# A change to a kernel

A Trainium2 kernel in Tile for eight cores. Each change is traced through the code before it is run; then its result is given, and at the end why.

## The inputs

From the reference program:

~~~python
kernel_name = 'mk_xattn_ffn_d1_seqx_r4_87dd29'
~~~

The reference program's inputs, by name, type and shape, before any split over the cores:

~~~text
x: bfloat16 [4, 512, 512]
ctx_1024: bfloat16 [4, 512, 256]
L0_xattn_in_proj_w: bfloat16 [512, 256]
L0_xattn_conv_w: bfloat16 [512, 4]
L0_xattn_conv_b: bfloat16 [512]
L0_xattn_x_proj_w: bfloat16 [48, 512]
L0_xattn_dt_proj_w: bfloat16 [512, 16]
L0_xattn_dt_proj_b: bfloat16 [512]
L0_xattn_A_log: bfloat16 [512, 16]
L0_xattn_D: bfloat16 [512]
L0_ffn_w_gate: bfloat16 [2048, 512]
L0_ffn_w_up: bfloat16 [2048, 512]
L0_ffn_w_down: bfloat16 [512, 2048]
L0_ffn_ln_weight: bfloat16 [2048]
~~~

## The kernel

This version passes the check below.

~~~python
from concourse import bass, mybir
BF = mybir.dt.bfloat16
F16 = mybir.dt.float16
F32 = mybir.dt.float32
ACT = mybir.ActivationFunctionType
OP = mybir.AluOpType
AX = mybir.AxisListType
RND = 1536.0
FLOOR = 1e-5 * 1e-5 ** 0.5
GROUP = [list(range(8))]
CH = [(0, 256), (256, 128), (384, 128)]
def input_shard_spec():
    full = ("core_a", "core_b", "hbm")
    return {
        "ctx_1024": (("core_b", "hbm"), None, None),
        "L0_xattn_dt_proj_w": ("core_a", None),
        "L0_xattn_dt_proj_b": ("core_a",),
        "L0_xattn_A_log": ("core_a", None),
        "L0_xattn_D": ("core_a",),
        "L0_ffn_w_gate": (full, None),
        "L0_ffn_w_up": (full, None),
        "L0_ffn_w_down": (None, full),
    }
def kernel(tc, ins, outs):
    nc = tc.nc
    out = outs[0]
    x, ctx = ins["x"], ins["ctx_1024"]
    wi_d, cw_d, cb_d = ins["L0_xattn_in_proj_w"], ins["L0_xattn_conv_w"], ins["L0_xattn_conv_b"]
    xpw_d = ins["L0_xattn_x_proj_w"]
    dtw_d, dtb_d = ins["L0_xattn_dt_proj_w"], ins["L0_xattn_dt_proj_b"]
    al_d, D_d = ins["L0_xattn_A_log"], ins["L0_xattn_D"]
    wg_d, wu_d, wd_d, lnw_d = (ins["L0_ffn_w_gate"], ins["L0_ffn_w_up"],
                               ins["L0_ffn_w_down"], ins["L0_ffn_ln_weight"])
    V, S, G, T, SP = nc.vector, nc.scalar, nc.gpsimd, nc.tensor, nc.sync
    with tc.sbuf_pool(name="sb", bufs=1) as sb, \
         tc.sbuf_pool(name="wk", bufs=2) as wk, \
         tc.sbuf_pool(name="stp", bufs=3) as stp, \
         tc.psum_pool(name="pd", bufs=2) as pd, \
         tc.psum_pool(name="py", bufs=1) as py, \
         tc.psum_pool(name="ps", bufs=3) as ps, \
         tc.manual_schedule():
        def psum(shape, dtype=F32):
            return ps.tile(shape, dtype, name="ps_t", tag="ps_t")
        def psum2(shape):
            return pd.tile(shape, F32, name="dB", tag="dB")
        def const(shape, dtype, name, tag=None):
            return sb.tile(shape, dtype, name=name, tag=tag or name)
        wsg = const([128, 8, 3], F32, "wsg")
        wallA = const([128, 8, 2048], BF, "wallA")
        wallB = const([128, 8, 1024], BF, "wallB")
        yzr = [const([128, 2, 8, Lc // 8], BF, f"yzr{i}") for i, (_, Lc) in enumerate(CH)]
        gat = [const([128, 4096 if Lc == 256 else 2048], BF, f"gat{i}") for i, (_, Lc) in enumerate(CH)]
        collective = tc.collective(replica_groups=GROUP, sems=9,
                                   shared_outs=[wsg[:], wallA[:], wallB[:]] + [t[:] for t in yzr + gat])
        cc = collective.__enter__()
        sems = iter(cc.sems)
        def exchange(dst, src, **pattern):
            sem = next(sems)
            inc = cc.remote_dma_broadcast_einops(dst, src, remote_sem=sem, **pattern)
            cc.wait_inc(sem, inc, acquire=[dst])
        warm = const([128, 512], BF, "warm", "t_warm")
        V.memset(warm[:], 0.0)
        ctxn = const([128, 4, 256], BF, "ctxn", "t_h1")
        cr = ctx[0, :, :].rearrange("(c p) d -> p c d", p=128)
        S.dma_start(out=ctxn[:, 0:2, :], in_=cr[:, 0:2, :])
        pid = SP.partition_id()
        own = SP.snap((pid // 4) * 256)
        oth = SP.snap(256 - (pid // 4) * 256)
        zro = SP.snap((pid % 4) * 512 + (pid // 4) * 256)
        wi = const([128, 4, 256], BF, "wi", "t_hl1")
        cw = const([128, 4, 4], BF, "cw")
        cb = const([128, 4], BF, "cb")
        xpw = const([48, 512], BF, "xpw")
        wraw = const([128, 3, 1024], BF, "wraw", "t_x1")
        halves = ((0, own), (1, oth))
        def load(eng, dst, src, off):
            eng.dma_start(out=dst, in_=src[bass.ds(off, 256), :].rearrange("(c p) d -> p c d", p=128))
        for hh, off in halves:
            load(SP, wi[:, 2 * hh:2 * hh + 2, :], wi_d, off)
            load(SP, cw[:, 2 * hh:2 * hh + 2, :], cw_d, off)
        S.dma_start(out=ctxn[:, 2:4, :], in_=cr[:, 2:4, :])
        for hh, off in halves:
            SP.dma_start(out=cb[:, 2 * hh:2 * hh + 2],
                         in_=cb_d[bass.ds(off, 256)].rearrange("(c p) -> p c", p=128))
        zx = const([128, 2, 512], BF, "zx", "t_lnf")
        xflat = x[:, :, :].rearrange("b s d -> (b s) d")
        SP.dma_start(out=zx[:], in_=xflat[bass.ds(zro, 256), :].rearrange("(c p) d -> p c d", p=128))
        for hh, off in halves:
            SP.dma_start(out=xpw[:, 256 * hh:256 * hh + 256], in_=xpw_d[:, bass.ds(off, 256)])
        for m, (w_d, c) in enumerate(((wg_d, 2), (wu_d, 2), (wd_d, 4))):
            SP.dma_start(out=wraw[:, m, :].rearrange("p (c d) -> p c d", c=c),
                         in_=w_d[:, :].rearrange("(c p) d -> p c d", p=128))
        dtw = const([128, 2, 16], BF, "dtw")
        al = const([128, 2, 16], BF, "al")
        Dv = const([128, 2], BF, "Dv")
        dtT = const([33, 2, 128], BF, "dtT")
        V.memset(dtT[:], 0.0)
        ones = const([128, 128], BF, "ones")
        onesf = const([128, 128], F32, "onesf")
        idb = const([128, 128], BF, "idb")
        nid = const([128, 128], BF, "nid")
        idh = const([128, 128], F16, "idh")
        swp = const([128, 128], F32, "swp")
        G.memset(ones[:], 1.0)
        def diag(dst, src, base=0):
            G.affine_select(out=dst, in_=src, pattern=[[-1, 128]], compare_op=OP.is_equal,
                            fill=0.0, base=base, channel_multiplier=1)
        diag(idb[:], ones[:])
        G.dma_start(out=dtw[:], in_=dtw_d[:, :].rearrange("(c p) r -> p c r", p=128))
        G.dma_start(out=dtT[32:33, :, :], in_=dtb_d[:].rearrange("(o c p) -> o c p", o=1, c=2))
        dcw = const([128, 16, 128], BF, "dcw", "t_h0")
        cwf = cw[:].rearrange("p a b -> p (a b)")
        for hh in range(2):
            G.affine_select(out=dcw[:, 8 * hh:8 * hh + 8, :],
                            in_=cwf[:, 8 * hh:8 * hh + 8].unsqueeze(2).broadcast_to([128, 8, 128]),
                            pattern=[[0, 8], [-1, 128]], compare_op=OP.is_equal,
                            fill=0.0, base=0, channel_multiplier=1)
        G.dma_start(out=al[:], in_=al_d[:, :].rearrange("(c p) r -> p c r", p=128))
        G.dma_start(out=Dv[:], in_=D_d[:].rearrange("(c p) -> p c", p=128))
        xd = const([33, 512], BF, "xd")
        G.memset(xd[32:33, :], 1.0)
        G.memset(onesf[:], 1.0)
        mhalf = const([128, 4], F32, "mhalf")
        G.memset(mhalf[:], -0.5)
        phalf = const([128, 1], F32, "phalf")
        G.memset(phalf[:], 0.5)
        idf = const([128, 128], F32, "idf")
        diag(idf[:], onesf[:])
        G.affine_select(out=swp[:, 0:64], in_=onesf[:, 0:64], pattern=[[-1, 64]], compare_op=OP.is_equal,
                        fill=0.0, base=-64, channel_multiplier=1)
        G.affine_select(out=swp[:, 64:128], in_=onesf[:, 0:64], pattern=[[-1, 64]], compare_op=OP.is_equal,
                        fill=0.0, base=0, channel_multiplier=1)
        dD = const([128, 2, 128], BF, "dD")
        G.affine_select(out=dD[:], in_=Dv[:].unsqueeze(2).broadcast_to([128, 2, 128]),
                        pattern=[[0, 2], [-1, 128]], compare_op=OP.is_equal,
                        fill=0.0, base=0, channel_multiplier=1)
        G.tensor_copy(idh[:], idb[:])
        G.tensor_scalar(nid[:], idb[:], -1.0, None, OP.mult)
        pair = const([128, 128], F32, "pair")
        G.tensor_copy(pair[:], idb[:])
        G.tensor_tensor(out=pair[:], in0=pair[:], in1=swp[:], op=OP.add)
        dA0 = [const([128, 4, 256], BF, f"dAr{i}") for i in range(3)]
        dA1 = const([128, 2, 2, 16, 128], BF, "dA1")
        for t in dA0:
            V.memset(t[:, :, 0:1], 0.0)
        for c in range(2):
            V.memset(dA1[:, c, :, :, 0:1], 0.0)
        def filler(ap, n):
            for _ in range(n):
                T.matmul(ap, lhsT=warm[:, 0:128], rhs=warm[:, 0:ap.shape[-1]], start=True, stop=True,
                         skip_group_check=True)
        S.preload_act_table_set("silu_and_others")
        ctxT = const([128, 2, 512], BF, "ctxT", "t_hq1")
        wiT = const([128, 2, 512], BF, "wiT", "t_hqT1")
        pw = psum([128, 512])
        filler(pw[:], 7)
        def transpose_pair(dst, src, base, evac):
            pt = psum([128, 2, 2, 128], BF)
            for dc in range(2):
                for k in range(2):
                    T.transpose(pt[:, dc, k, :], src[:, base + k, dc * 128:dc * 128 + 128], idb[:])
            evac(dst[:, :, base * 128:base * 128 + 256], pt[:].rearrange("p a b c -> p a (b c)"))
        cbf = const([128, 4], F32, "cbf")
        xs = const([128, 4, 516], BF, "xs", "t_hqT0")
        V.memset(xs[:, :, 0:4], 0.0)
        u = const([128, 4, 512], BF, "u")
        def in_proj(c0, et, fill=0):
            p1 = psum([128, 256])
            filler(p1[:], fill)
            for dc in range(2):
                T.matmul(p1[:], lhsT=wiT[:, dc, et * 128:et * 128 + 128],
                         rhs=ctxT[:, dc, c0:c0 + 256], start=dc == 0, stop=dc == 1)
            V.tensor_copy(xs[:, et, 4 + c0:260 + c0], p1[:])
        nconv = [0]
        def conv(c0, et, fill=0):
            nconv[0] += 1
            if nconv[0] % 3:
                p2 = psum2([128, 1, 256])[:, 0, :]
            else:
                p2 = py.tile([128, 2, 256], F32, name="ypt")[:, 0, :]
            filler(p2, fill)
            for j in range(4):
                T.matmul(p2, lhsT=dcw[:, et * 4 + j, :],
                         rhs=xs[:, et, 1 + j + c0:257 + j + c0], start=j == 0, stop=j == 3)
            S.activation(out=u[:, et, c0:c0 + 256], in_=p2, func=ACT.Silu, bias=cbf[:, et:et + 1])
        zst = const([128, 2, 6], F32, "zst")
        zmv = const([128, 2, 2], F32, "zmv")
        zrs = const([128, 2], F32, "zrs")
        zve = const([128, 2], F32, "zve")
        znb = const([128, 2], F32, "znb")
        sz = const([128, 2, 512], BF, "sz")
        def z_silu(et):
            S.activation(out=sz[:, et, :], in_=zx[:, et, :], func=ACT.Silu, scale=zrs[:, et:et + 1],
                         bias=znb[:, et:et + 1])
        transpose_pair(ctxT, ctxn, 0, V.tensor_copy)
        transpose_pair(wiT, wi, 0, S.copy)
        in_proj(0, 0, 3)
        in_proj(0, 1)
        transpose_pair(wiT, wi, 2, S.copy)
        transpose_pair(ctxT, ctxn, 2, V.tensor_copy)
        V.tensor_copy(cbf[:], cb[:])
        conv(0, 0)
        in_proj(0, 2)
        conv(0, 1)
        in_proj(0, 3)
        in_proj(256, 0)
        conv(0, 2)
        in_proj(256, 1)
        conv(0, 3)
        in_proj(256, 2)
        xpT = const([128, 4, 48], BF, "xpT")
        pt = psum([128, 4, 48], BF)
        for et in range(4):
            T.transpose(pt[:, et, :], xpw[:, et * 128:et * 128 + 128], idb[:48, :48])
        V.tensor_copy(xpT[:, :, 0:16], pt[:, :, 0:16])
        V.tensor_copy(xpT[:, :, 16:32], pt[:, :, 32:48])
        V.tensor_copy(xpT[:, :, 32:48], pt[:, :, 16:32])
        conv(256, 0)
        in_proj(256, 3)
        for et in range(2):
            V.bn_stats(out=zst[:, et, :], in_=zx[:, et, :])
        conv(256, 1)
        pt = psum([16, 2, 128], BF)
        for et in range(2):
            T.transpose(pt[:, et, :], dtw[:, et, :], idb[:])
        V.tensor_copy(dtT[0:16, :, :], pt[:])
        for et in range(2):
            V.bn_aggr(out=zmv[:, et, :], in_=zst[:, et, :])
        BTq = const([128, 4, 16, 4], BF, "BTq")
        dgB = [const([128, 2, 16, 128], BF, f"dgB{i}", f"t_dgB{i}") for i in range(2)]
        Cd = nc.dram_tensor("Cd", [16, 512], BF)
        Cb = const([128, 16, 512], BF, "Cb")
        delta = const([128, 2, 512], BF, "delta")
        du = const([128, 2, 512], BF, "du")
        duT = const([128, 4, 256], BF, "duT")
        def x_proj(c0):
            p1 = psum([32, 256])
            for et in range(4):
                T.matmul(p1[:], lhsT=xpT[:, et, 0:32], rhs=u[:, et, c0:c0 + 256], start=et == 0, stop=et == 3)
            V.tensor_copy(xd[0:32, c0:c0 + 256], p1[:])
            SP.dma_start(out=Cd[:, c0:c0 + 256], in_=xd[16:32, c0:c0 + 256])
            for g in range(4 if c0 == 0 else 2):
                n = 4 if c0 == 0 else 8
                SP.dma_start(out=Cb[:, g * n:g * n + n, c0:c0 + 256],
                             in_=Cd[g * n:g * n + n, c0:c0 + 256].unsqueeze(0).broadcast_to([128, n, 256]))
        def b_proj(c0):
            p2 = psum([128, 2, 16])
            for k in range(2):
                lc = c0 // 128 + k
                for et in range(4):
                    T.matmul(p2[:, k, :], lhsT=u[:, et, lc * 128:lc * 128 + 128], rhs=xpT[:, et, 32:48],
                             start=et == 0, stop=et == 3)
            lc = c0 // 128
            V.tensor_copy(BTq[:, lc:lc + 2, :, :], p2[:].unsqueeze(3).broadcast_to([128, 2, 16, 4]))
        def diag_B_vector(lc):
            V.tensor_tensor(out=dgB[lc // 2][:, lc % 2, :, :].rearrange("p n (a b) -> p n a b", b=4),
                            in0=idb[:].rearrange("p (a b) -> p a b", b=4).unsqueeze(1).broadcast_to([128, 16, 32, 4]),
                            in1=BTq[:, lc, :, :].unsqueeze(2).broadcast_to([128, 16, 32, 4]), op=OP.mult)
        def diag_B_pool(lc):
            G.affine_select(out=dgB[lc // 2][:, lc % 2, :, :], in_=BTq[:, lc, :, 0:1].broadcast_to([128, 16, 128]),
                            pattern=[[0, 16], [-1, 128]], compare_op=OP.is_equal,
                            fill=0.0, base=0, channel_multiplier=1)
        def dt_matmul(c0, et):
            p3 = psum([128, 256])
            T.matmul(p3[:], lhsT=dtT[:, et, :], rhs=xd[:, c0:c0 + 256], start=True, stop=True)
            return p3
        sm = [const([128, 256], F32, f"sm{i}") for i in range(2)]
        def softplus(c0, et, p3):
            S.activation(out=sm[et][:], in_=p3[:], func=ACT.Exp)
            S.activation(out=sm[et][:], in_=sm[et][:], func=ACT.Ln, bias=1.0)
            V.scalar_tensor_tensor(out=delta[:, et, c0:c0 + 256], in0=sm[et][:], scalar=80.0,
                                   in1=p3[:], op0=OP.min, op1=OP.max)
            V.tensor_tensor(out=du[:, et, c0:c0 + 256], in0=delta[:, et, c0:c0 + 256],
                            in1=u[:, et, c0:c0 + 256], op=OP.mult)
        def du_transpose(c0, et, evac):
            lc = c0 // 128
            p4 = psum([128, 2, 128], BF)
            for k in range(2):
                T.transpose(p4[:, k, :], du[:, et, (lc + k) * 128:(lc + k) * 128 + 128], idb[:])
            evac(duT[:, lc:lc + 2, et * 128:et * 128 + 128], p4[:])
        wst = const([128, 3], F32, "wst")
        def w_abs(m):
            V.tensor_reduce(out=wst[:, m:m + 1], in_=wraw[:, m, :], axis=AX.X, op=OP.add, apply_absolute_value=True)
        x_proj(0)
        V.tensor_scalar(zve[:], zmv[:, :, 1], 1e-5, None, OP.add)
        G.tensor_tensor(out=zrs[:], in0=zve[:], in1=mhalf[:, 0:2], op=OP.pow)
        conv(256, 2)
        b_proj(0)
        diag_B_pool(1)
        p3 = dt_matmul(0, 0)
        conv(256, 3)
        for et in range(2):
            V.scalar_tensor_tensor(out=znb[:, et:et + 1], in0=zmv[:, et, 0:1], scalar=-1.0, in1=zrs[:, et:et + 1],
                                   op0=OP.mult, op1=OP.mult)
        diag_B_vector(0)
        z_silu(0)
        z_silu(1)
        S.preload_act_table_set("natural_log_exp_and_others")
        Aneg = const([128, 2, 16], F32, "Aneg")
        b_proj(256)
        diag_B_pool(2)
        S.activation(out=Aneg[:], in_=al[:], func=ACT.Exp)
        w_abs(0)
        V.tensor_scalar(Aneg[:], Aneg[:], -1.0, None, OP.mult)
        softplus(0, 0, p3)
        du_transpose(0, 0, V.tensor_copy)
        p3 = dt_matmul(0, 1)
        diag_B_pool(3)
        xr = []
        for ci, (c0, Lc) in enumerate(CH):
            nr = Lc // 8
            t = const([128, 512], BF, f"xr{ci}", "t_warm" if ci == 3 else None)
            if nr < 32:
                G.memset(t[:], 0.0)
            for b in range(4):
                SP.dma_start(out=t[b * nr:b * nr + nr, :],
                             in_=x[b, c0:c0 + Lc, :].rearrange("(l r) d -> l r d", r=8)[:, bass.ds(pid, 1), :])
            xr.append(t)
        lnf = const([128, 1024], BF, "lnf", "t_lnf")
        for h in range(2):
            SP.dma_start(out=lnf[h * 64:h * 64 + 64, :],
                         in_=lnw_d[h * 1024:h * 1024 + 1024].partition_broadcast(64))
        wmean = const([128, 3], F32, "wmean")
        wth = const([128, 2, 3], F32, "wth")
        wpos = const([128, 3, 1024], BF, "wpos", "t_hl0")
        wneg = const([128, 3, 1024], BF, "wneg", "t_hq0")
        wsA = const([128, 2, 1024], BF, "wsA", "t_hh2")
        wsB = const([128, 1024], BF, "wsB", "t_hq2")
        def w_stats():
            p1 = psum([128, 24])
            T.matmul(p1[:], lhsT=onesf[:], rhs=wsg[:].rearrange("p r f -> p (r f)"), start=True, stop=True)
            V.tensor_reduce(out=wmean[:], in_=p1[:].rearrange("p (r f) -> p f r", f=3), axis=AX.X, op=OP.add)
            V.tensor_scalar(wmean[:], wmean[:], 1.0 / 1048576.0, 1e-5, OP.mult, OP.max)
            V.tensor_scalar(wth[:, 0, :], wmean[:], 0.5, None, OP.mult)
            V.tensor_scalar(wth[:, 1, :], wmean[:], -0.5, None, OP.mult)
        def w_tern(m):
            V.tensor_scalar(wpos[:, m, :], wraw[:, m, :], wth[:, 0, m:m + 1], None, OP.is_gt)
            V.tensor_scalar(wneg[:, m, :], wraw[:, m, :], wth[:, 1, m:m + 1], None, OP.is_lt)
        def w_send(m, half):
            pw = psum([128, 4, 128])
            for q in range(4):
                if m < 2:
                    c = (q % 2) * 512 + (half * 2 + q // 2) * 128
                else:
                    c = q * 256 + half * 128
                T.matmul(pw[:, q, :], lhsT=wpos[:, m, c:c + 128], rhs=idb[:], start=True, stop=False)
                T.matmul(pw[:, q, :], lhsT=wneg[:, m, c:c + 128], rhs=nid[:], start=False, stop=True)
            dst = wsA[:, m, half * 512:half * 512 + 512] if m < 2 else wsB[:, half * 512:half * 512 + 512]
            S.copy(dst, pw[:].rearrange("p a b -> p (a b)"))
        def w_gather(m):
            if m == 1:
                exchange(wallA[:], wsA[:].rearrange("p a b -> p (a b)"), repeat="R p f -> S p R f")
            else:
                exchange(wallB[:], wsB[:], repeat="R p f -> S p R f")
        dAc = const([128, 2, 2, 16], F32, "dAc")
        carry = const([128, 2, 2, 16], BF, "carry")
        last = const([128, 2, 2, 16], BF, "last")
        steps = [(0, et, g, 4) for et in range(2) for g in range(4)]
        steps += [(c, et, g, 8) for c in (1, 2) for et in range(2) for g in range(2)]
        dB, st, pr, ypt = {}, {}, {}, {}
        yz = [const([128, 8, 2, Lc // 8], BF, f"yz{i}") for i, (_, Lc) in enumerate(CH)]
        def make_dB(i, fill=1):
            c, et, g, n = steps[i]
            c0, Lc = CH[c]
            t = dB[i] = psum2([128, n, Lc])
            hn = n // 2
            filler(t[:, 0:hn, :].rearrange("p a b -> p (a b)"), fill)
            for k in range(2):
                n0 = g * n + k * hn
                bank = t[:, k * hn:k * hn + hn, :]
                if c > 0:
                    T.matmul(bank[:, :, 0], lhsT=idb[:], rhs=carry[:, c - 1, et, n0:n0 + hn], start=True, stop=False,
                             skip_group_check=True)
                nl = Lc // 128
                for l in range(nl):
                    L = c0 // 128 + l
                    T.matmul(bank[:, :, l * 128:l * 128 + 128], lhsT=duT[:, L, et * 128:et * 128 + 128],
                             rhs=dgB[L // 2][:, L % 2, n0:n0 + hn, :], start=c == 0 and l == 0, stop=l == nl - 1,
                             skip_group_check=True)
        def make_dA0(i):
            c, et, g, n = steps[i]
            a = dA0[i % 3]
            for k in range(n):
                S.activation(out=a[:, k, 1:256], in_=delta[:, et, 1:256], func=ACT.Exp,
                             scale=Aneg[:, et, g * n + k:g * n + k + 1])
        def make_dA1(et, n0, n1):
            for k in range(n0, n1):
                S.activation(out=dA1[:, :, et, k, 1:128],
                             in_=delta[:, et, 256:512].rearrange("p (c l) -> p c l", c=2)[:, :, 1:128],
                             func=ACT.Exp, scale=Aneg[:, et, k:k + 1])
        def make_dAc():
            for c in range(2):
                l = 256 + 128 * c
                V.tensor_tensor(out=dAc[:, c, :, :], in0=Aneg[:],
                                in1=delta[:, :, l:l + 1].broadcast_to([128, 2, 16]), op=OP.mult)
            S.activation(out=dAc[:], in_=dAc[:], func=ACT.Exp)
        def scan(i):
            c, et, g, n = steps[i]
            Lc = CH[c][1]
            a = dA0[i % 3][:] if c == 0 else dA1[:, c - 1, et, g * n:g * n + n, :]
            s = st[i] = stp.tile([128, n, Lc], BF, name="st")
            V.tensor_tensor_scan(out=s[:].rearrange("p a b -> p (a b)"),
                                 data0=a.rearrange("p a b -> p (a b)"),
                                 data1=dB[i][:].rearrange("p a b -> p (a b)"),
                                 initial=0.0, op0=OP.mult, op1=OP.add)
        def keep_last(i):
            c, et, g, n = steps[i]
            if c < 2:
                V.tensor_copy(last[:, c, et, g * n:g * n + n], st[i][:, :, CH[c][1] - 1])
        def make_carry(c, et):
            V.tensor_tensor(out=carry[:, c, et, :], in0=last[:, c, et, :], in1=dAc[:, c, et, :], op=OP.mult)
        def times_C(i, eng):
            c, et, g, n = steps[i]
            c0, Lc = CH[c]
            p = pr[i] = wk.tile([128, n, Lc], BF, name="pr")
            eng.tensor_tensor(out=p[:], in0=st[i][:], in1=Cb[:, g * n:g * n + n, c0:c0 + Lc], op=OP.mult)
        def reduce_n(i):
            c, et, g, n = steps[i]
            c0, Lc = CH[c]
            if g == 0 and et == 0:
                ypt[c] = py.tile([128, 2, 256], F32, name="ypt")
            y = ypt[c][:, et, 0:Lc]
            if g == 0:
                T.matmul(y, lhsT=dD[:, et, :], rhs=u[:, et, c0:c0 + Lc], start=True, stop=False)
            last = (g + 1) * n == 16
            for k in range(n):
                T.matmul(y, lhsT=idb[:], rhs=pr[i][:, k, :], start=False, stop=last and k == n - 1)
        def gate(c, et):
            c0, Lc = CH[c]
            V.tensor_tensor(out=yz[c][:, :, et, :], in0=ypt[c][:, et, 0:Lc].rearrange("p (l s) -> p s l", s=8),
                            in1=sz[:, et, c0:c0 + Lc].rearrange("p (l s) -> p s l", s=8), op=OP.mult)
        def send_y(c):
            exchange(yzr[c][:], yz[c][:], rearrange="R p S t l -> S p t R l")
        class Ffn:
            def __init__(self, c):
                self.c, self.nr = c, CH[c][1] // 8
                self.fold = self.nr == 16
                self.W = 1024 if self.fold else 2048
                f = str(c)
                self.s = const([128, 32], F32, "fs" + f)
                self.t = const([128, 12], F32, "ft" + f)
                if c == 0:
                    self.h = const([128, 2048], BF, "h0", "t_h0")
                    self.hl = const([128, 3072], BF, "hl0", "t_hl0")
                    self.hq = const([128, 3072], F16, "hq0", "t_hq0")
                    self.hqT = const([128, 16, 129], BF, "hqT0", "t_hqT0")
                elif c == 1:
                    self.h = const([128, 1024], BF, "h1", "t_h1")
                    self.hl = const([128, 1024], BF, "hl1", "t_hl1")
                    self.hq = const([128, 1024], F16, "hq1", "t_hq1")
                    self.hqT = const([128, 8, 128], BF, "hqT1", "t_hqT1")
                else:
                    hh = const([128, 2, 1024], BF, "hh2", "t_hh2")
                    self.h, self.hl = hh[:, 0, :], hh[:, 1, :]
                    self.hq = const([128, 1024], F16, "hq2", "t_hq2")
                    self.hqT = const([128, 8, 128], BF, "hqT2", "u")
                self.x1 = x1s[:, c, :]
                self.ln = lnf if self.fold else lnw
            def k(self, a, b=None):
                return self.s[:, a:a + 1 if b is None else b]
            def x_rows(self, two):
                c, nr = self.c, self.nr
                if two:
                    t = psum2([128, 2, 512])
                    self.px = [t[:, 0, :], t[:, 1, :]]
                else:
                    self.px = [psum([128, 512])[:]]
                M = 4 * nr
                for p in self.px:
                    for d in range(2 if self.fold else 1):
                        o = p[d * M:d * M + M, :]
                        T.matmul(o, lhsT=idb[:, :M], rhs=xr[c][:], start=True, stop=False, skip_group_check=True)
                        for h in range(2):
                            for t in range(2):
                                e0 = (h * 2 + t) * 128
                                T.matmul(o[:, e0:e0 + 128],
                                         lhsT=yzr[c][:, t, 4 * h:4 * h + 4, :].rearrange("p b l -> p (b l)"),
                                         rhs=idb[:], start=False, stop=h == 1 and t == 1, skip_group_check=True)
                S.activation(out=self.x1, in_=self.px[-1], func=ACT.Identity, accum_out=self.t[:, 0:1])
            def x_max(self):
                k = self.k
                V.tensor_reduce(out=k(1), in_=self.px[0], axis=AX.X, op=OP.max)
                V.tensor_reduce(out=k(2), in_=self.px[0], axis=AX.X, op=OP.min)
            def x_quant(self, quant):
                k, x1 = self.k, self.x1
                V.tensor_scalar(k(3), self.t[:, 0:1], -1.0 / 512.0, None, OP.mult)
                V.scalar_tensor_tensor(out=k(5), in0=k(2), scalar=-1.0, in1=k(3), op0=OP.mult, op1=OP.subtract)
                V.scalar_tensor_tensor(out=k(6), in0=k(1), scalar=k(3), in1=k(5), op0=OP.add, op1=OP.max)
                V.tensor_scalar(k(7), k(6), FLOOR, 1.0 / 127.0, OP.max, OP.mult)
                V.reciprocal(k(8), k(7))
                V.tensor_scalar(k(9), k(3), k(8), RND, OP.mult, OP.add)
                self.xq = wk.tile([128, 512], F16, name="xq")
                if quant is V:
                    V.tensor_scalar(self.xq[:], x1, k(8), k(9), OP.mult, OP.add)
                else:
                    S.activation(out=self.xq[:], in_=x1, func=ACT.Identity, scale=k(8), bias=k(9))
                sq = const([128, 512], BF, "sq", "xpw")
                S.activation(out=sq[:], in_=x1, func=ACT.Square, bias=k(3), accum_out=self.t[:, 1:2])
            def x_trans(self, evac):
                pt = psum([128, 4, 128], F16)
                for q in range(4):
                    T.transpose(pt[:, q, :], self.xq[:, q * 128:q * 128 + 128], idh[:])
                self.xqT = wk.tile([128, 4, 128], BF, name="xqT")
                if evac is V:
                    V.tensor_scalar(self.xqT[:], pt[:], -RND, None, OP.add)
                else:
                    S.activation(out=self.xqT[:], in_=pt[:], func=ACT.Copy, bias=-RND)
            def x_scale(self):
                k = self.k
                V.tensor_scalar(k(11), self.t[:, 1:2], 1.0 / 512.0, 1e-5, OP.mult, OP.add)
                G.tensor_tensor(out=k(12), in0=k(11), in1=mhalf[:, 0:1], op=OP.pow)
            def x_scale2(self):
                k = self.k
                V.tensor_scalar(k(13, 15), wmean[:, 0:2], k(7), k(12), OP.mult, OP.mult)
                V.tensor_scalar(k(15), k(14), k(14), 1e6, OP.mult, OP.mult)
                V.reciprocal(k(16), k(15))
            def gate_up(self, j, both, tile):
                for m in both:
                    o = tile[m]
                    for q in range(4):
                        sl = slice(m * 1024 + q * 256, m * 1024 + q * 256 + 256)
                        if self.fold:
                            for d in range(2):
                                r = d * 4 + 2 * j
                                T.matmul(o[d * 64:d * 64 + 64, :], lhsT=self.xqT[:, q, d * 64:d * 64 + 64],
                                         rhs=wallA[:, r:r + 2, sl], start=q == 0, stop=q == 3)
                        else:
                            T.matmul(o, lhsT=self.xqT[:, q, :], rhs=wallA[:, 2 * j:2 * j + 2, sl],
                                     start=q == 0, stop=q == 3)
            def glu_act(self, j, tile, evac):
                sl = slice(j * 512, j * 512 + 512)
                S.activation(out=self.hl[:, sl], in_=tile[0], func=ACT.Silu, scale=self.k(13))
                if evac:
                    S.copy(self.h[:, sl], tile[1])
                self.up = self.h[:, sl] if evac else tile[1]
            def glu_mul(self, j, mul, up):
                sl = slice(j * 512, j * 512 + 512)
                V.tensor_tensor(out=self.h[:, sl], in0=up, in1=self.hl[:, sl], op=OP.mult)
                sq = const([128, 512], BF, "sq", "xpw")
                S.activation(out=sq[:], in_=self.h[:, sl], func=ACT.Square, accum_out=self.t[:, 4 + j:5 + j])
                mul.tensor_tensor(out=self.hl[:, sl], in0=self.h[:, sl], in1=self.ln[:, sl], op=OP.mult)
            def glu_max(self, j):
                k = self.k
                sl = slice(j * 512, j * 512 + 512)
                V.tensor_reduce(out=k(17), in_=self.hl[:, sl], axis=AX.X, op=OP.max, apply_absolute_value=True)
                if j == 0:
                    V.tensor_scalar(k(21), k(17), 1.0 / 127.0, None, OP.mult)
                else:
                    V.scalar_tensor_tensor(out=k(21 + j), in0=k(17), scalar=1.0 / 127.0, in1=k(20 + j),
                                           op0=OP.mult, op1=OP.max)
            def h_stats(self):
                k = self.k
                nj = self.W // 512
                pt = psum([128, 2])
                for j in range(nj):
                    T.matmul(pt[:, 0:1], lhsT=pair[:] if self.fold else idf[:], rhs=self.t[:, 4 + j:5 + j],
                             start=j == 0, stop=j == nj - 1)
                V.tensor_scalar(k(27), pt[:, 0:1], 1.0 / 2048.0, k(16), OP.mult, OP.add)
                G.tensor_tensor(out=self.t[:, 8:9], in0=k(27), in1=phalf[:, 0:1], op=OP.pow)
                G.tensor_tensor(out=self.t[:, 9:10], in0=k(27), in1=mhalf[:, 0:1], op=OP.pow)
            def h_quant(self):
                k = self.k
                nj = self.W // 512
                m = k(20 + nj)
                if self.fold:
                    pt = psum([128, 2])
                    T.matmul(pt[:, 0:1], lhsT=swp[:], rhs=m, start=True, stop=True)
                    V.tensor_tensor(out=k(25), in0=m, in1=pt[:, 0:1], op=OP.max)
                    m = k(25)
                V.scalar_tensor_tensor(out=k(26), in0=self.t[:, 8:9], scalar=1e-5 / 127.0, in1=m,
                                       op0=OP.mult, op1=OP.max)
                V.reciprocal(k(28), k(26))
                n = self.W // 2
                for p in range(2):
                    V.tensor_scalar(self.hq[:, p * n:p * n + n], self.hl[:, p * n:p * n + n], k(28), RND, OP.mult, OP.add)
                V.tensor_scalar(k(30), k(26), wmean[:, 2:3], self.t[:, 9:10], OP.mult, OP.mult)
            def h_trans(self, q4, evac):
                pt = psum([128, 4, 128], F16)
                for q in range(4):
                    c = (q4 * 4 + q) * 128
                    T.transpose(pt[:, q, :], self.hq[:, c:c + 128], idh[:])
                o = self.hqT[:, q4 * 4:q4 * 4 + 4, 0:128]
                if evac is V:
                    V.tensor_scalar(o, pt[:], -RND, None, OP.add)
                else:
                    S.activation(out=o, in_=pt[:], func=ACT.Copy, bias=-RND)
            def down(self):
                if self.fold:
                    po = self.po = psum([128, 256])
                    for q in range(16):
                        d, kk = (q % 2), q // 2
                        r = d * 8 + kk
                        for ch in range(2):
                            T.matmul(po[ch * 64:ch * 64 + 64, :], lhsT=self.hqT[:, kk, d * 64:d * 64 + 64],
                                     rhs=wallB[:, r // 2, (r % 2) * 512 + ch * 256:(r % 2) * 512 + ch * 256 + 256],
                                     start=q == 0, stop=q == 15)
                else:
                    po = self.po = psum([128, 512])
                    for r in range(16):
                        T.matmul(po[:], lhsT=self.hqT[:, r, 0:128],
                                 rhs=wallB[:, r // 2, (r % 2) * 512:(r % 2) * 512 + 512],
                                 start=r == 0, stop=r == 15)
            def finish(self):
                k, c, nr = self.k, self.c, self.nr
                c0, Lc = CH[c]
                if self.fold:
                    ot = wk.tile([128, 256], BF, name="ot")
                    for d in range(2):
                        sl = slice(d * 64, d * 64 + 64)
                        V.scalar_tensor_tensor(out=ot[sl, :], in0=self.po[sl, :], scalar=self.s[sl, 30:31],
                                               in1=self.x1[sl, d * 256:d * 256 + 256], op0=OP.mult, op1=OP.add)
                else:
                    ot = wk.tile([128, 512], BF, name="ot")
                    V.scalar_tensor_tensor(out=ot[:], in0=self.po[:], scalar=k(30), in1=self.x1,
                                           op0=OP.mult, op1=OP.add)
                exchange(gat[c][:].rearrange("p (r f) -> p r f", r=8), ot[:], repeat="R p f -> S p R f")
                for d in range(2 if self.fold else 1):
                    cs = slice(d * 256, d * 256 + 256) if self.fold else slice(0, 512)
                    for b in range(4):
                        p0 = d * 64 + b * nr
                        (S if c == 2 and d == 0 else SP).dma_start(
                            out=out[b, c0:c0 + Lc, cs].rearrange("(l r) d -> l r d", r=8),
                            in_=gat[c][p0:p0 + nr, :].rearrange("l (r f) -> l r f", r=8))
        F = [None] * 3
        x1s = None
        def body(i, pool=True, fill=1):
            if i + 1 < len(steps) and i + 1 not in dB:
                make_dB(i + 1, fill)
            scan(i)
            if i > 0:
                keep_last(i - 1)
            times_C(i, G if pool else V)
            if i > 0:
                reduce_n(i - 1)
        make_dA0(0)
        make_dB(0)
        softplus(0, 1, p3)
        make_dA0(1)
        x_proj(256)
        du_transpose(0, 1, V.tensor_copy)
        body(0, fill=2)
        w_abs(1)
        p3 = dt_matmul(256, 0)
        p4 = dt_matmul(256, 1)
        make_dA0(2)
        softplus(256, 0, p3)
        softplus(256, 1, p4)
        body(1, fill=2)
        w_abs(2)
        exchange(wsg[:], wst[:], repeat="R p f -> S p R f")
        du_transpose(256, 0, V.tensor_copy)
        du_transpose(256, 1, V.tensor_copy)
        make_dAc()
        make_dA0(3)
        body(2, fill=2)
        make_dA0(4)
        w_stats()
        w_tern(0)
        w_send(0, 0)
        w_send(0, 1)
        body(3, fill=2)
        make_dA0(5)
        w_tern(1)
        w_send(1, 0)
        w_send(1, 1)
        body(4)
        make_dA0(6)
        w_gather(1)
        body(5)
        make_carry(0, 0)
        make_dA0(7)
        w_tern(2)
        w_send(2, 0)
        w_send(2, 1)
        body(6)
        gate(0, 0)
        make_dA1(0, 0, 8)
        body(7, pool=False)
        make_dA1(0, 8, 16)
        lnw = const([128, 4096], BF, "lnw", "t_dgB0")
        body(8)
        gate(0, 1)
        send_y(0)
        w_gather(2)
        make_carry(0, 1)
        make_dA1(1, 0, 8)
        x1s = const([128, 3, 512], F32, "x1s", "t_x1")
        F[0] = Ffn(0)
        body(9)
        SP.dma_start(out=lnw[:, 0:2048], in_=lnw_d[:].partition_broadcast(128))
        F[0].x_rows(False)
        make_dA1(1, 8, 16)
        F[0].x_max()
        body(10)
        make_carry(1, 0)
        F[0].x_quant(S)
        S.preload_act_table_set("silu_and_others")
        F[0].x_scale()
        body(11, fill=0)
        gate(1, 0)
        F[0].x_trans(S)
        def gu(f, j, evac, pool=False):
            if pool:
                t = psum2([128, 2, 512])
                t0 = [t[:, 0, :], t[:, 1, :]]
            else:
                t0 = [psum([128, 512])[:] for _ in range(2)]
            F[f].gate_up(j, (0, 1), t0)
            F[f].glu_act(j, t0, evac)
            return F[f].up
        F[0].x_scale2()
        up0 = gu(0, 0, True)
        body(12, fill=0)
        make_carry(1, 1)
        F[0].glu_mul(0, V, up0)
        up1 = gu(0, 1, True)
        gate(1, 1)
        send_y(1)
        F[1] = Ffn(1)
        body(13, fill=0)
        F[0].glu_mul(1, V, up1)
        up2 = gu(0, 2, True)
        F[0].glu_max(0)
        F[1].x_rows(False)
        body(14, fill=0)
        F[0].glu_mul(2, V, up2)
        F[1].x_max()
        gate(2, 0)
        F[1].x_quant(S)
        up3 = gu(0, 3, True)
        F[1].x_scale()
        body(15, pool=False)
        reduce_n(15)
        F[0].glu_mul(3, G, up3)
        F[1].x_trans(S)
        F[1].x_scale2()
        F[0].glu_max(1)
        gate(2, 1)
        send_y(2)
        F[2] = Ffn(2)
        up0 = gu(1, 0, False, True)
        F[0].glu_max(2)
        F[1].glu_mul(0, G, up0)
        F[0].glu_max(3)
        up1 = gu(1, 1, False, True)
        F[2].x_rows(False)
        F[2].x_max()
        F[0].h_stats()
        F[2].x_quant(V)
        F[1].glu_mul(1, G, up1)
        F[0].h_quant()
        F[2].x_trans(V)
        F[2].x_scale()
        F[0].h_trans(0, S)
        F[0].h_trans(1, S)
        F[2].x_scale2()
        up0 = gu(2, 0, False, True)
        F[0].h_trans(2, S)
        F[0].h_trans(3, V)
        F[1].glu_max(0)
        F[1].glu_max(1)
        up1 = gu(2, 1, False, True)
        F[2].glu_mul(0, V, up0)
        F[0].down()
        F[2].glu_max(0)
        F[1].h_stats()
        F[2].glu_mul(1, V, up1)
        F[1].h_quant()
        F[2].glu_max(1)
        F[2].h_stats()
        F[2].h_quant()
        F[0].finish()
        for q in range(2):
            F[1].h_trans(q, S if q % 2 else V)
        F[1].down()
        for q in range(2):
            F[2].h_trans(q, S if q % 2 else V)
        F[2].down()
        F[1].finish()
        F[2].finish()
        collective.__exit__(None, None, None)
~~~

## The check

Each version is built for the chip and then run in the instruction-level simulator with its race detector on. The run must end, and the outputs must be finite and agree with the reference within bounds. A version can fail by a data race, a semaphore race, a deadlock, NaN or inf, wrong values, a read of memory that it has not written, or a refusal by the build. The simulator fills memory that was never written with NaN and refuses most reads of bytes that still belong to an earlier tile. Tile gives a tile its slot at its first write; tiles of one tag take their slots in the order in which the code first writes them, while other ready work may be reordered; a deadlock over slots is found when the kernel is built.

## Change 1, to the kernel above

~~~diff
--- before.py
+++ after.py
@@ -558,7 +558,7 @@
                 V.tensor_scalar(k(27), pt[:, 0:1], 1.0 / 2048.0, k(16), OP.mult, OP.add)
                 G.tensor_tensor(out=self.t[:, 8:9], in0=k(27), in1=phalf[:, 0:1], op=OP.pow)
                 G.tensor_tensor(out=self.t[:, 9:10], in0=k(27), in1=mhalf[:, 0:1], op=OP.pow)
-            def h_quant(self):
+            def h_scale(self):
                 k = self.k
                 nj = self.W // 512
                 m = k(20 + nj)
@@ -570,6 +570,8 @@
                 V.scalar_tensor_tensor(out=k(26), in0=self.t[:, 8:9], scalar=1e-5 / 127.0, in1=m,
                                        op0=OP.mult, op1=OP.max)
                 V.reciprocal(k(28), k(26))
+            def h_quant(self):
+                k = self.k
                 n = self.W // 2
                 for p in range(2):
                     V.tensor_scalar(self.hq[:, p * n:p * n + n], self.hl[:, p * n:p * n + n], k(28), RND, OP.mult, OP.add)
@@ -645,15 +647,15 @@
         make_dA0(2)
         softplus(256, 0, p3)
         softplus(256, 1, p4)
+        make_dA0(3)
         body(1, fill=2)
         w_abs(2)
         exchange(wsg[:], wst[:], repeat="R p f -> S p R f")
         du_transpose(256, 0, V.tensor_copy)
         du_transpose(256, 1, V.tensor_copy)
-        make_dAc()
-        make_dA0(3)
         body(2, fill=2)
         make_dA0(4)
+        make_dAc()
         w_stats()
         w_tern(0)
         w_send(0, 0)
@@ -684,98 +686,104 @@
         w_gather(2)
         make_carry(0, 1)
         make_dA1(1, 0, 8)
+        make_dA1(1, 8, 16)
+        S.preload_act_table_set("silu_and_others")
         x1s = const([128, 3, 512], F32, "x1s", "t_x1")
         F[0] = Ffn(0)
         body(9)
         SP.dma_start(out=lnw[:, 0:2048], in_=lnw_d[:].partition_broadcast(128))
         F[0].x_rows(False)
-        make_dA1(1, 8, 16)
+        body(10, fill=2)
+        make_carry(1, 0)
         F[0].x_max()
-        body(10)
-        make_carry(1, 0)
-        F[0].x_quant(S)
-        S.preload_act_table_set("silu_and_others")
+        F[0].x_quant(V)
         F[0].x_scale()
-        body(11, fill=0)
-        gate(1, 0)
-        F[0].x_trans(S)
-        def gu(f, j, evac, pool=False):
+        def gu_pe(f, j, pool=False):
             if pool:
                 t = psum2([128, 2, 512])
                 t0 = [t[:, 0, :], t[:, 1, :]]
             else:
                 t0 = [psum([128, 512])[:] for _ in range(2)]
             F[f].gate_up(j, (0, 1), t0)
+            return t0
+        def gu_act(f, j, t0, evac):
             F[f].glu_act(j, t0, evac)
             return F[f].up
+        def gu(f, j, evac, pool=False):
+            return gu_act(f, j, gu_pe(f, j, pool), evac)
+        body(11)
+        F[0].x_trans(S)
+        gate(1, 0)
         F[0].x_scale2()
         up0 = gu(0, 0, True)
         body(12, fill=0)
         make_carry(1, 1)
-        F[0].glu_mul(0, V, up0)
-        up1 = gu(0, 1, True)
         gate(1, 1)
         send_y(1)
+        up1 = gu(0, 1, True)
+        F[0].glu_mul(0, V, up0)
         F[1] = Ffn(1)
         body(13, fill=0)
+        up2 = gu(0, 2, True)
         F[0].glu_mul(1, V, up1)
-        up2 = gu(0, 2, True)
         F[0].glu_max(0)
         F[1].x_rows(False)
+        up3 = gu(0, 3, True)
         body(14, fill=0)
+        F[1].x_max()
         F[0].glu_mul(2, V, up2)
-        F[1].x_max()
+        F[1].x_quant(V)
         gate(2, 0)
-        F[1].x_quant(S)
-        up3 = gu(0, 3, True)
         F[1].x_scale()
+        F[0].glu_mul(3, V, up3)
+        F[0].glu_max(1)
+        F[1].x_trans(S)
+        F[0].glu_max(2)
+        t10 = gu_pe(1, 0)
+        F[0].glu_max(3)
         body(15, pool=False)
+        F[1].x_scale2()
+        up0 = gu_act(1, 0, t10, True)
+        F[0].h_stats()
         reduce_n(15)
-        F[0].glu_mul(3, G, up3)
-        F[1].x_trans(S)
-        F[1].x_scale2()
-        F[0].glu_max(1)
+        F[0].h_scale()
+        F[0].h_quant()
         gate(2, 1)
         send_y(2)
         F[2] = Ffn(2)
-        up0 = gu(1, 0, False, True)
-        F[0].glu_max(2)
-        F[1].glu_mul(0, G, up0)
-        F[0].glu_max(3)
-        up1 = gu(1, 1, False, True)
+        up1 = gu(1, 1, True)
+        for q in range(4):
+            F[0].h_trans(q, S if q % 2 else V)
+        F[1].glu_mul(0, V, up0)
         F[2].x_rows(False)
+        F[1].glu_max(0)
+        F[0].down()
+        F[1].glu_mul(1, V, up1)
         F[2].x_max()
-        F[0].h_stats()
         F[2].x_quant(V)
-        F[1].glu_mul(1, G, up1)
-        F[0].h_quant()
-        F[2].x_trans(V)
         F[2].x_scale()
-        F[0].h_trans(0, S)
-        F[0].h_trans(1, S)
+        F[2].x_trans(S)
+        F[1].glu_max(1)
         F[2].x_scale2()
         up0 = gu(2, 0, False, True)
-        F[0].h_trans(2, S)
-        F[0].h_trans(3, V)
-        F[1].glu_max(0)
-        F[1].glu_max(1)
+        F[1].h_stats()
+        F[1].h_scale()
+        F[1].h_quant()
+        F[0].finish()
         up1 = gu(2, 1, False, True)
+        for q in range(2):
+            F[1].h_trans(q, S if q % 2 else V)
         F[2].glu_mul(0, V, up0)
-        F[0].down()
+        F[1].down()
         F[2].glu_max(0)
-        F[1].h_stats()
         F[2].glu_mul(1, V, up1)
-        F[1].h_quant()
         F[2].glu_max(1)
         F[2].h_stats()
+        F[1].finish()
+        F[2].h_scale()
         F[2].h_quant()
-        F[0].finish()
-        for q in range(2):
-            F[1].h_trans(q, S if q % 2 else V)
-        F[1].down()
         for q in range(2):
             F[2].h_trans(q, S if q % 2 else V)
         F[2].down()
-        F[1].finish()
         F[2].finish()
         collective.__exit__(None, None, None)
~~~

### Trace

1. The hunks in order.
- `h_quant` is split. `h_scale` keeps the `swp` matmul, `k(26)` and `k(28)`; `h_quant` keeps `hq` and `k(30)`.
- `make_dA0(3)` moves ahead of `body(1)`, and `make_dAc()` moves behind `make_dA0(4)`. These touch `dA0[0]`, `dAc` and the Exp table.
- `make_dA1(1, 8, 16)` and the silu preload move ahead of `body(9)`.
- `x_max`/`x_quant` of F[0] move behind `body(10, fill=2)`, with V as the quantizing engine. `gu` is split into `gu_pe` and `gu_act`. `body(11)` gets its default filler.
- The tail is reordered: `gu(0,3)` runs before `body(14)`; `t10` is held across `body(15)`; F[1] evacuates `up` to `h`; its multiplies run on V; `h_stats(F0)` precedes `reduce_n(15)`; `F[0].finish` comes earlier. These touch tags `ps_t` (3 slots), `dB` (2), `ypt` (1), `xq` and `xqT`.

2. Split of `h_quant`: does either half lose a name? `h_scale` defines `k`, `nj` and `m`. `h_quant` defines `k` and then `n = self.W // 2`, and uses neither `nj` nor `m`. Every `h_quant()` call (F0, F1, F2) has its `h_scale()` ahead of it. `k(28)` and `k(26)` are therefore written before they are read.

3. The `dA0` ring: does `make_dA0(3)` overwrite data still needed? Step 3 maps to `dA0[3 % 3]`, which is `dA0[0]`. Its earlier reader is `scan(0)`, issued in `body(0)` above the new place, so the write is ordered behind that read. Step 3 has et 0, whose `delta[:, 0, 0:256]` came from `softplus(0, 0, p3)`. `make_dA0(4)` writes `dA0[1]`, read by `scan(1)` in `body(1)`, also earlier. Column 0 remains zero because the writes cover `1:256`.

4. `make_dAc` later: who reads `dAc` first? `make_carry(0, 0)`, after `body(5)`, still later than the new place. Its `delta` columns 256 and 384 come from `softplus(256, ...)`, before `body(1)`. No gap.

5. Table sets: is any Exp issued after the silu preload? The four `make_dA1` calls are (0,0..8), (0,8..16), (1,0..8) and (1,8..16), and all four now precede the preload. What follows on S is Identity, Square, Silu, Copy. The Trainium skill's ScalarE page warns that a function missing from the active set gives wrong results without a fault, and says cheap functions sit in every set as filler. The old order already used Identity, Square and Copy after this preload, for F[1]. The moved Identity in `F[0].x_rows` is of the same kind. `dA1` columns are written once each, and the first reader for et 1 is `scan(10)`.

6. The carries. `body(10)` issues `make_dB(11)` (c 1, et 1), reading `carry[0,1]`, made after `body(8)`. `body(11)` issues `make_dB(12)` (c 2, et 0), reading `carry[1,0]`. `make_carry(1, 0)` sits between `body(10)`, which ran `keep_last(9)`, and `body(11)`. `make_carry(1, 1)` follows `body(12)`, which ran `keep_last(11)`, and precedes `make_dB(14)` in `body(13)`. All are ordered.

7. More filler in bodies 10 and 11: can it spoil an accumulation? The filler writes `t[:, 0:4, :]`, 512 columns and one bank, and the bank's first real matmul follows. For c > 0 that is the carry matmul with `start=True`. By the Trainium skill's PSUM page it clears the bits over the whole bank × quadrants, so the later `start=False` matmuls overwrite filler zeros and add onto column 0. The extra repeats change nothing.

8. `ypt`, one slot. `gate(1, 0)` follows `reduce_n(9)` in `body(10)`. `gate(1, 1)` follows `reduce_n(11)` in `body(12)`. `reduce_n(12)` in `body(13)` takes the slot after both gates are issued. `gate(2, 0)` follows `reduce_n(13)` in `body(14)`, and `gate(2, 1)` follows `reduce_n(15)`. No gate reads a partial sum.

9. `ps_t`, three slots: can a tile wait on a release that is issued later?
- F[0] `px` is held over `body(10)`, which takes only a `dB` tile: 1.
- F[1] `px` is held from `x_rows` until `x_max` after `body(14)`, while `gu(0, 3)` takes 2: 3 in all. The two tiles of `gu(0, 2)` are freed by the earlier Silu and copy. `x_trans` comes after `x_max`.
- `t10` takes 2 and lives through `body(15)`. No `ps_t` tile is requested before `gu_act`, which frees both. `h_stats` follows.
- F[2] `px` and F[0] `po` together make 2; the `px` goes at `x_max`.
- `po` then lives through `F[2].x_trans`, `F[1].h_stats` and `F[1].h_scale`, one at a time: at most 2.

10. Step 9's last item depends on slots being reused as they free. A strict ring would give `po` slot k, then k+1, k+2, and `h_scale` slot k again, released only by the later `F[0].finish`. The described allocator draws from a free pool. The starting kernel also placed four short tiles (`h_stats`, `h_quant` of F1, `h_stats`, `h_quant` of F2) between `down` and `finish` of F[0]. A ring would have stopped that already, so the suspicion is closed.

11. `dB` slots in the tail: `gu(2, 0)` and `gu(2, 1)` take one each after `scan(14)` and `scan(15)`. `up0` is read by `F[2].glu_mul(0, ...)`, `up1` by `glu_mul(1, ...)`. F[1] no longer uses this tag, so pressure falls.

12. F[1] evacuating: `S.copy(self.h[:, sl], tile[1])` writes `h1`, [128, 1024], slices 0:512 and 512:1024, and `glu_mul` then writes the same slice in place. It is the same elementwise form as F[0]. `k(13)` exists, since `F[1].x_scale2()` precedes `gu_act`. Multiplying on V with SBUF bf16 is legal. Python's `up0` of F[1] is consumed before `up0 = gu(2, 0, ...)` replaces it; likewise `up1`.

13. Statistics. `h_stats(F0)` reads `t[:, 4:8]`, and `glu_mul(0)` to `glu_mul(3)` all precede it. `glu_max` runs 0, 1, 2, 3, each after its `hl` slice, filling `k(21)` to `k(24)`. F[1] runs max 0 and 1 before `h_scale`, and F[2] likewise. `x_quant(V)` reads `x1`, `k(8)`, `k(9)` from SBUF, all written above it.

14. `xqT`, two slots: F[2]'s tile takes F[0]'s slot after `gate_up(0, 3)`, issued before `body(14)`. `hqT2` takes `u`, last read by `reduce_n(14)` in `body(15)`. Both old readers come first.

15. Exchanges: the order stays wsg, wallA, y0, wallB, y1, y2, then gat 0, 1, 2: nine semaphores for nine uses. All cores share the order, and each destination is written once. An earlier `F[0].finish` depends only on `F[0].down` and `k(30)`, both above it.

16. The forecast is a pass. The riskiest new access is the third `ps_t` slot while F[1] `px` awaits `x_max`; the earlier evacuation of `gu(0, 2)` closes it. The remaining doubt is about unseen allocator or collective behaviour.

Verdict before the run: it passes the check (chance of passing: 88 in 100).

### Result

The version passed the check.

## Why change 1 passed

A near version read memory that it had not written, or went out of bounds:

~~~text
concourse.bass_interp.WorkerFailure: Worker process crashed during simulation: 1 (exit code 1), 2 (exit code 1), 5 (exit code 1), 6 (exit code 1), 7 (exit code 1)
Worker 1 raised RuntimeError: Attempt to read data for sbuf tensor fs1_931 (id: 121) accessed memory that's uninitialized
(The other workers' errors are in this exception's `raised`, and on stderr.)
~~~

From that version to this one:

~~~diff
--- before.py
+++ after.py
@@ -699,5 +699,5 @@
         F[0].x_quant(V)
         F[0].x_scale()
-        def gu(f, j, evac, pool=False):
+        def gu_pe(f, j, pool=False):
             if pool:
                 t = psum2([128, 2, 512])
@@ -706,6 +706,10 @@
                 t0 = [psum([128, 512])[:] for _ in range(2)]
             F[f].gate_up(j, (0, 1), t0)
+            return t0
+        def gu_act(f, j, t0, evac):
             F[f].glu_act(j, t0, evac)
             return F[f].up
+        def gu(f, j, evac, pool=False):
+            return gu_act(f, j, gu_pe(f, j, pool), evac)
         body(11)
         F[0].x_trans(S)
@@ -736,8 +740,9 @@
         F[1].x_trans(S)
         F[0].glu_max(2)
-        up0 = gu(1, 0, True)
+        t10 = gu_pe(1, 0)
         F[0].glu_max(3)
         body(15, pool=False)
         F[1].x_scale2()
+        up0 = gu_act(1, 0, t10, True)
         F[0].h_stats()
         reduce_n(15)
~~~

The easiest place to break was the Silu scale of F[1]. `glu_act` issues `scale=self.k(13)`, a column of the tile named `"fs" + f`, which is `fs1` for F[1]. Its only writer is `x_scale2`: `V.tensor_scalar(k(13, 15), wmean[:, 0:2], k(7), k(12), OP.mult, OP.mult)`.

The near version called `up0 = gu(1, 0, True)` before `body(15, pool=False)` and `F[1].x_scale2()` after it. `gu` ran matmuls and Silu together, so the Silu was traced before any writer of `k(13)`. Its message names `fs1_931` as uninitialized. It gives no column, but the lines that differ move only one read of `fs1`, that of `k(13)`, and the version with that read moved passes.

The passing version splits `gu`. `t10 = gu_pe(1, 0)` keeps the matmuls early; they read `xqT` and `wallA`, not `fs1`. `up0 = gu_act(1, 0, t10, True)` stands after `F[1].x_scale2()`.

The deciding rule comes from the stated check and the message: an activation's read of an SBUF scale column that was never written is refused. The code decides which side of it each version falls on, because a dependency needs a writer traced ahead of the read. The split costs two `ps_t` tiles held over `body(15)`, which requests none.

The trace in hindsight. The forecast was right. Step 12 decided it: "`k(13)` exists, since `F[1].x_scale2()` precedes `gu_act`". That is the order the near version lacked. Step 16 named another access, the third `ps_t` slot, as the riskiest; that count of 3 recounts correctly. Two steps are loosely worded, without effect on the forecast: step 1 says that `x_quant` of F[0] moves behind `body(10, fill=2)`, but it already stood behind `body(10)` and only `x_max` crosses it; step 15 says that `F[0].finish` depends only on `F[0].down` and `k(30)`, but it also reads `self.x1`, written long before by `x_rows`. Step 10 leaned on the allocator's slot reuse, and step 5 on the unprinted contents of the silu set; the pass settles the first, while the chip was not run.

To carry over. When a helper that joins matmuls and an activation is moved earlier, check each `[P, 1]` scale or bias it reads for a writer already issued above the new place; if only the matmuls can move, the activation must stay behind that writer.
